# A change to a kernel

A Trainium2 kernel in Tile. Each change is traced through the code before it is run; then its result is given, and at the end why.

## The inputs

From the reference program:

~~~python
kernel_name = 'mk_adj_ffn_d1_adj_256_4eeb09'
def setup_inputs(seed: int = 0):
    np.random.seed(seed)
    _w = jnp.asarray
    def _rec_inputs():
        import jax
        import jax.numpy as jnp
        _gk = jax.random.key(seed)
        x = -0.001003 + 1 * jax.random.normal(jax.random.fold_in(_gk, 1), (3327, 256), jnp.float32)
        _w = (1.0 + jnp.arange(3327, dtype=jnp.float32)) ** -0.5
        _w = _w / _w.mean()
        _pij = jnp.clip(0.00240457 * _w[:, None] * _w[None, :], 0.0, 1.0)
        _a = jax.random.uniform(jax.random.fold_in(_gk, 2), (3327, 3327)) < _pij
        _a = jnp.logical_or(_a, jnp.eye(3327, dtype=bool))
        _af = _a.astype(jnp.float32)
        adj = _af
        return x, adj
    x, adj = _rec_inputs()
    def _L0_gnn_setup():
        import jax, jax.numpy as jnp
        import numpy as np
        N = 6144
        H = 4
        D = 64
        IN_F = 256
        OUT_F = 256
        ALPHA = 0.2
        LN_EPS = 1e-05
        ADJ_P = 0.005
        key = jax.random.key(seed)
        k1, k2, k3, k4 = jax.random.split(key, 4)
        x = jax.random.normal(k1, (N, IN_F), dtype=jnp.float32)
        u = jax.random.uniform(k2, (N, N))
        adj = (u < ADJ_P).astype(jnp.float32)
        adj = jnp.maximum(adj, jnp.eye(N, dtype=jnp.float32))
        lim_W = 1.414 * np.sqrt(6.0 / (IN_F + OUT_F))
        W = jax.random.uniform(k3, (IN_F, OUT_F), minval=-lim_W, maxval=lim_W, dtype=jnp.float32)
        lim_a = 1.414 * np.sqrt(6.0 / (2 * D + 1))
        a = jax.random.uniform(k4, (2 * D, 1), minval=-lim_a, maxval=lim_a, dtype=jnp.float32)
        gamma = jnp.ones((OUT_F,), dtype=jnp.float32)
        beta = jnp.zeros((OUT_F,), dtype=jnp.float32)
        return {'x': x, 'adj': adj, 'W': W, 'a': a, 'gamma': gamma, 'beta': beta}
    _L0_gnn_all = _L0_gnn_setup()
    _L0_gnn_in = {k: v for k, v in _L0_gnn_all.items() if k in ('W', 'a', 'gamma', 'beta', )}
    del _L0_gnn_all
    def _L0_ffn_setup():
        import jax, jax.numpy as jnp
        import numpy as np
        D_MODEL = 256
        N_EXPERTS = 16
        HIDDEN = 512
        SCALE = 0.02
        key = jax.random.key(seed)
        ks = jax.random.split(key, 5)
        x = jax.random.normal(ks[0], (4, 8192, D_MODEL), dtype=jnp.float32)
        gate_w = jax.random.normal(ks[1], (D_MODEL, N_EXPERTS), dtype=jnp.float32) * SCALE
        gate_b = jnp.zeros((N_EXPERTS,), dtype=jnp.float32)
        w1 = jax.random.normal(ks[2], (N_EXPERTS, D_MODEL, HIDDEN), dtype=jnp.float32) * SCALE
        w2 = jax.random.normal(ks[3], (N_EXPERTS, D_MODEL, HIDDEN), dtype=jnp.float32) * SCALE
        w3 = jax.random.normal(ks[4], (N_EXPERTS, HIDDEN, D_MODEL), dtype=jnp.float32) * SCALE
        return {'x': x, 'gate_w': gate_w, 'gate_b': gate_b, 'w1': w1, 'w2': w2, 'w3': w3}
    _L0_ffn_all = _L0_ffn_setup()
    _L0_ffn_in = {k: v for k, v in _L0_ffn_all.items() if k in ('gate_w', 'gate_b', 'w1', 'w2', 'w3', )}
    del _L0_ffn_all
    return {
        "x": x,
        "adj": adj,
        "L0_gnn_W": _L0_gnn_in["W"],
        "L0_gnn_a": _L0_gnn_in["a"],
        "L0_gnn_gamma": _L0_gnn_in["gamma"],
        "L0_gnn_beta": _L0_gnn_in["beta"],
        "L0_ffn_gate_w": _L0_ffn_in["gate_w"],
        "L0_ffn_gate_b": _L0_ffn_in["gate_b"],
        "L0_ffn_w1": _L0_ffn_in["w1"],
        "L0_ffn_w2": _L0_ffn_in["w2"],
        "L0_ffn_w3": _L0_ffn_in["w3"],
    }
~~~

## The kernel

This version passes the check below.

~~~python
from contextlib import ExitStack
import concourse.bass as bass
import concourse.tile as tile
from concourse import mybir
from concourse._compat import with_exitstack
from concourse.masks import make_identity
F32 = mybir.dt.float32
FR = mybir.dt.float32r
BF = mybir.dt.bfloat16
AF = mybir.ActivationFunctionType
ALU = mybir.AluOpType
AX = mybir.AxisListType
P = 128
N = 3327
NT = 26
NP = NT * P
D = 256
H = 4
DH = 64
NE = 16
HID = 512
KC = D // P
JC = HID // P
GT = 4
GROUPS = [list(range(t, min(t + GT, NT))) for t in range(0, NT, GT)]
NG = len(GROUPS)
ALPHA = 0.2
EPS = 1e-5
NEG = -9000000000000000.0
CAP = 512
CT = CAP // P
PIECES = -(-NP // CAP)
LIST = PIECES * CAP
ROW = D + 4
NONE = float(1 << 20)
I32 = mybir.dt.int32
U32 = mybir.dt.uint32
@with_exitstack
def gnn_moe(ctx: ExitStack, tc: tile.TileContext, x, adj_t, W, a, gamma, beta, gate_w, gate_b, w1, w2, w3, out):
    nc = tc.nc
    const = ctx.enter_context(tc.tile_pool(name="const", bufs=1))
    wpool = ctx.enter_context(tc.tile_pool(name="wpool", bufs=2))
    def row_broadcast(ap, size, name):
        t = const.tile([P, size], F32, name=name)
        nc.scalar.dma_start(t, bass.AP(tensor=ap.tensor, offset=ap.offset, ap=[[0, P], [1, size]]))
        return t
    X = []
    def load_x(g):
        tiles = GROUPS[g]
        xg = const.tile([P, len(tiles), D], F32, name=f"x{g}")
        r0 = tiles[0] * P
        nc.sync.dma_start(xg, x[r0:r0 + len(tiles) * P, :].rearrange("(t p) d -> p t d", p=P))
        X.append(xg)
    load_x(0)
    a_bc = row_broadcast(a, 2 * DH, "a_bc")
    w_sb = const.tile([P, KC, D + H], F32, name="w_sb")
    nc.scalar.dma_start(w_sb[:, :, :D], W.rearrange("(k p) d -> p k d", p=P))
    load_x(1)
    beta_bc = row_broadcast(beta, D, "beta_bc")
    gamma_bc = row_broadcast(gamma, D, "gamma_bc")
    gb_bc = row_broadcast(gate_b, NE, "gb_bc")
    gw_sb = const.tile([P, KC, NE], F32, name="gw_sb")
    nc.scalar.dma_start(gw_sb, gate_w.rearrange("(k p) e -> p k e", p=P))
    ident = const.tile([P, P], F32, name="ident")
    make_identity(nc, ident)
    ones = const.tile([P, P], BF, name="ones")
    nc.vector.memset(ones, 1.0)
    neg_half = const.tile([P, GT], F32, name="neg_half")
    nc.vector.memset(neg_half, -0.5)
    number = const.tile([P, NE], F32, name="number")
    nc.gpsimd.iota(number, pattern=[[1, NE]], base=0, channel_multiplier=0, allow_small_or_imprecise_dtypes=True)
    before = const.tile([P, P], BF, name="before")
    nc.gpsimd.affine_select(before, ones, pattern=[[1, P]], base=0, channel_multiplier=-1,
                            compare_op=ALU.is_gt, fill=0.0)
    token = const.tile([P, NT], I32, name="token")
    nc.gpsimd.iota(token, pattern=[[P, NT]], base=0, channel_multiplier=1)
    base = const.tile([P, NE], F32, name="base")
    nc.gpsimd.iota(base, pattern=[[LIST, NE]], base=0, channel_multiplier=0, allow_small_or_imprecise_dtypes=True)
    column = const.tile([P, P], F32, name="column")
    nc.gpsimd.iota(column, pattern=[[1, P]], base=0, channel_multiplier=0, allow_small_or_imprecise_dtypes=True)
    piece = const.tile([P, NE, CT], F32, name="piece")
    nc.gpsimd.iota(piece, pattern=[[LIST // P, NE], [1, CT]], base=0, channel_multiplier=0,
                   allow_small_or_imprecise_dtypes=True)
    code = const.tile([P, NT], F32, name="code")
    nc.gpsimd.iota(code, pattern=[[P, NT]], base=1, channel_multiplier=1, allow_small_or_imprecise_dtypes=True)
    listed = const.tile([P, NE, CT], F32, name="listed")
    nc.vector.memset(listed, 0.0)
    index = const.tile([P, NE, CT], I32, name="index")
    where = const.tile([P, NT, 2], I32, name="where")
    tot = const.tile([P, NE], BF, name="tot")
    nc.vector.memset(tot, 0.0)
    chunks = const.tile([P, NE], I32, name="chunks")
    more = const.tile([P, 1], I32, name="more")
    a_sum = const.tile([P, DH], F32, name="a_sum")
    nc.vector.tensor_add(a_sum, a_bc[:, :DH], a_bc[:, DH:])
    normed = tc.dram_tile([NP, ROW], F32, name="normed")
    WE = {}
    def load_expert(e):
        t1 = wpool.tile([P, KC, HID], F32, name="w1e")
        t2 = wpool.tile([P, KC, HID], F32, name="w2e")
        t3 = wpool.tile([P, JC, D], F32, name="w3e")
        nc.sync.dma_start(t1, w1[e].rearrange("(k p) h -> p k h", p=P))
        nc.sync.dma_start(t2, w2[e].rearrange("(k p) h -> p k h", p=P))
        nc.sync.dma_start(t3, w3[e].rearrange("(j p) o -> p j o", p=P))
        WE[e] = (t1, t2, t3)
    with ExitStack() as gnn:
        hpool = gnn.enter_context(tc.tile_pool(name="hpool", bufs=1))
        stage = gnn.enter_context(tc.tile_pool(name="stage", bufs=3))
        masks = gnn.enter_context(tc.tile_pool(name="masks", bufs=3))
        work = gnn.enter_context(tc.tile_pool(name="work", bufs=2))
        tiny = gnn.enter_context(tc.tile_pool(name="tiny", bufs=2))
        ps_agg = gnn.enter_context(tc.tile_pool(name="ps_agg", bufs=4, space=bass.MemoryType.PSUM))
        ps_tr = gnn.enter_context(tc.tile_pool(name="ps_tr", bufs=2, space=bass.MemoryType.PSUM))
        ps_mm = gnn.enter_context(tc.tile_pool(name="ps_mm", bufs=2, space=bass.MemoryType.PSUM))
        def moments(src, T, name):
            mv = tiny.tile([P, GT, 2], F32, name=f"mv_{name}")
            for t in range(T):
                st = tiny.tile([P, 6], F32, name="st", bufs=4)
                nc.vector.bn_stats(st, src[t])
                nc.vector.bn_aggr(mv[:, t, :], st)
            rs = tiny.tile([P, 2, GT], F32, name=f"rs_{name}")
            nc.vector.tensor_scalar(rs[:, 0, :T], mv[:, :T, 1], EPS, None, op0=ALU.add)
            nc.gpsimd.tensor_tensor(rs[:, 0, :T], rs[:, 0, :T], neg_half[:, :T], op=ALU.pow)
            nc.vector.scalar_tensor_tensor(rs[:, 1, :T], mv[:, :T, 0], -1.0, rs[:, 0, :T], op0=ALU.mult, op1=ALU.mult)
            return rs
        def normalize(dst, src, rs, t):
            nc.scalar.activation(dst, src, AF.Identity, bias=rs[:, 1, t:t + 1], scale=rs[:, 0, t:t + 1])
        def transposed(src):
            pt = ps_tr.tile([P, KC, P], F32, name="pt")
            for k in range(KC):
                nc.tensor.transpose(pt[:, k, :], src[:, k * P:(k + 1) * P], ident)
            return pt
        for k in range(KC):
            ha = work.tile([P, H, DH], F32, name="ha", bufs=1)
            nc.vector.tensor_tensor(ha, w_sb[:, k, :D].rearrange("p (h d) -> p h d", h=H),
                                    a_sum[:, None, :].to_broadcast([P, H, DH]), op=ALU.mult)
            nc.vector.tensor_reduce(w_sb[:, k, D:], ha, AX.X, ALU.add)
        HI, LO = [], []
        er = hpool.tile([P, NT, H], F32, name="er")
        total = hpool.tile([P, KC, NT], F32, name="total")
        def h_stage(g):
            tiles = GROUPS[g]
            T = len(tiles)
            hi = hpool.tile([P, T, D + 2], FR, name=f"hi{g}")
            lo = hpool.tile([P, T, D], FR, name=f"lo{g}")
            nc.gpsimd.memset(hi[:, :, D:].bitcast(F32), 1.0)
            rs = moments([X[g][:, t, :] for t in range(T)], T, "x")
            for t in range(T):
                n = tiles[t]
                xn = work.tile([P, D], F32, name="xn")
                normalize(xn, X[g][:, t, :], rs, t)
                pt = transposed(xn)
                xnt = work.tile([P, KC, P], F32, name="xnt")
                for k in range(KC):
                    nc.scalar.activation(xnt[:, k, :], pt[:, k, :], AF.Identity, accum_out=total[:, k, n:n + 1])
                ph = ps_mm.tile([P, D + H], F32, name="ph")
                for k in range(KC):
                    nc.tensor.matmul(ph, xnt[:, k, :], w_sb[:, k, :], start=(k == 0), stop=(k == KC - 1))
                nc.scalar.copy(hi[:, t, :D], ph[:, :D])
                nc.vector.tensor_tensor(lo[:, t, :], ph[:, :D], hi[:, t, :D].bitcast(F32), op=ALU.subtract)
                nc.vector.tensor_copy(er[:, n, :], ph[:, D:])
            nc.gpsimd.tensor_tensor(X[g], X[g], beta_bc[:, None, :].to_broadcast([P, T, D]), op=ALU.add)
            HI.append(hi)
            LO.append(lo)
        on_off = hpool.tile([P, 2, NT, H], F32, name="on_off")
        csum = hpool.tile([P, D], F32, name="csum")
        def row_terms():
            nc.vector.scalar_tensor_tensor(er, er, ALPHA, er, op0=ALU.mult, op1=ALU.max)
            top = tiny.tile([P, NT, H], F32, name="top", bufs=1)
            nc.vector.tensor_scalar(top, er, NEG, None, op0=ALU.max)
            nc.vector.tensor_tensor(on_off[:, 0], er, top, op=ALU.subtract)
            nc.vector.tensor_scalar(on_off[:, 1], top, -1.0, NEG, op0=ALU.mult, op1=ALU.add)
            nc.vector.tensor_scalar(on_off, on_off, -150.0, None, op0=ALU.max)
            nc.scalar.activation(on_off, on_off, AF.Exp)
            sums = tiny.tile([P, KC], F32, name="sums", bufs=1)
            nc.vector.tensor_reduce(sums, total, AX.X, ALU.add)
            wide = work.tile([P, KC, P], F32, name="xnt")
            nc.vector.tensor_copy(wide, sums[:, :, None].to_broadcast([P, KC, P]))
            pc = ps_mm.tile([P, D + H], F32, name="ph")
            for k in range(KC):
                nc.tensor.matmul(pc[:, :D], wide[:, k, :], w_sb[:, k, :D], start=(k == 0), stop=(k == KC - 1))
            nc.scalar.copy(csum, pc[:, :D])
        def finish(g, agg):
            tiles = GROUPS[g]
            T = len(tiles)
            def heads(ap):
                return ap[:, :, None].to_broadcast([P, T, H])
            deg = heads(agg[:, :T, D])
            c = tiny.tile([P, 2, T, H], F32, name=f"c{T}")
            den = tiny.tile([P, 2, T, H], F32, name=f"den{T}")
            for i, kind in enumerate((float(N), 0.0)):
                nc.vector.scalar_tensor_tensor(c[:, i], deg, kind, on_off[:, i, tiles[0]:tiles[0] + T, :],
                                               op0=ALU.is_equal, op1=ALU.max)
            nc.vector.tensor_tensor(den[:, 0], c[:, 0], deg, op=ALU.mult)
            nc.vector.scalar_tensor_tensor(den[:, 1], deg, float(N), c[:, 1], op0=ALU.subtract, op1=ALU.mult)
            nc.vector.tensor_sub(den[:, 0], den[:, 0], den[:, 1])
            nc.vector.reciprocal(den[:, 1], den[:, 0])
            nc.vector.tensor_sub(c[:, 0], c[:, 0], c[:, 1])
            nc.vector.tensor_mul(c, c, den[:, 1:2].to_broadcast([P, 2, T, H]))
            hp = work.tile([P, GT, D], F32, name="hp")
            for t in range(T):
                for h in range(H):
                    nc.scalar.mul(hp[:, t, h * DH:(h + 1) * DH], csum[:, h * DH:(h + 1) * DH], c[:, 1, t, h:h + 1])
            yield
            wide = [P, T * H, DH]
            hv = hp[:, :T, :].rearrange("p t (h d) -> p (t h) d", h=H)
            av = agg[:, :T, :D]
            for t in range(T):
                at = agg[:, t, :D].rearrange("p (h d) -> p h d", h=H)
                nc.vector.tensor_tensor(at, at, c[:, 0, t, :, None].to_broadcast([P, H, DH]), op=ALU.mult)
            nc.vector.tensor_add(hp[:, :T, :], hp[:, :T, :], av)
            rs = moments([hp[:, t, :] for t in range(T)], T, "hp")
            yield
            for t in range(T):
                normalize(hp[:, t, :], hp[:, t, :], rs, t)
            nc.vector.tensor_tensor(hp[:, :T, :], hp[:, :T, :], gamma_bc[:, None, :].to_broadcast([P, T, D]), op=ALU.mult)
            nc.vector.tensor_add(X[g], X[g], hp[:, :T, :])
            r0 = tiles[0] * P
            nc.sync.dma_start(out[r0:r0 + T * P, :].rearrange("(t p) d -> p t d", p=P), X[g])
            yield
            rs = moments([X[g][:, t, :] for t in range(T)], T, "x1")
            yield
            pay = work.tile([P, GT, ROW], F32, name="pay")
            xt = work.tile([P, GT, KC, P], F32, name="xt", bufs=1)
            for t in range(T):
                normalize(pay[:, t, :D], X[g][:, t, :], rs, t)
            yield
            for t in range(T):
                pt = transposed(pay[:, t, :D])
                nc.scalar.copy(xt[:, t], pt)
            yield
            pl = ps_mm.tile([P, D + H], F32, name="ph")
            for t in range(T):
                for k in range(KC):
                    nc.tensor.matmul(pl[:, t * NE:(t + 1) * NE], xt[:, t, k, :], gw_sb[:, k, :],
                                     start=(k == 0), stop=(k == KC - 1))
            lg = tiny.tile([P, T, NE], F32, name=f"lg{T}")
            nc.vector.tensor_tensor(lg, pl[:, :T * NE].rearrange("p (t e) -> p t e", e=NE),
                                    gb_bc[:, None, :].to_broadcast([P, T, NE]), op=ALU.add)
            best = tiny.tile([P, T, 8], F32, name=f"best{T}")
            who = tiny.tile([P, T, 8], U32, name=f"who{T}")
            for t in range(T):
                nc.vector.max(best[:, t, :], lg[:, t, :])
                nc.vector.max_index(who[:, t, :], best[:, t, :], lg[:, t, :])
            names = pay[:, :T, D + 2:D + 4]
            nc.vector.tensor_copy(names, who[:, :, :2])
            hot = tiny.tile([P, T, 2, NE], F32, name=f"hot{T}")
            both = tiny.tile([P, T, NE], BF, name=f"both{T}")
            nc.vector.tensor_tensor(hot, number[:, None, None, :].to_broadcast([P, T, 2, NE]),
                                    names[:, :, :, None].to_broadcast([P, T, 2, NE]), op=ALU.is_equal)
            nc.vector.tensor_add(both, hot[:, :, 0, :], hot[:, :, 1, :])
            yield
            pl = ps_mm.tile([P, D + H], F32, name="ph")
            bv = both.rearrange("p t e -> p (t e)")
            nc.tensor.matmul(pl[:, :T * NE], before, bv, start=True, stop=False)
            for s in range(1, T):
                nc.tensor.matmul(pl[:, s * NE:T * NE], ones, bv[:, :(T - s) * NE], start=False, stop=False)
            nc.tensor.matmul(pl[:, :T * NE], ones, tot[:, None, :].to_broadcast([P, T, NE]), start=False, stop=True)
            more_tot = tiny.tile([P, NE], F32, name="more_tot")
            nc.vector.tensor_reduce(more_tot, both.rearrange("p t e -> p e t"), AX.X, ALU.add)
            nc.vector.tensor_add(tot, tot, more_tot)
            gap = tiny.tile([P, 2, T], F32, name=f"gap{T}")
            nc.vector.tensor_sub(gap[:, 0], best[:, :, 1], best[:, :, 0])
            nc.scalar.activation(gap[:, 0], gap[:, 0], AF.Exp)
            nc.vector.tensor_scalar(gap[:, 1], gap[:, 0], 1.0, None, op0=ALU.add)
            nc.vector.reciprocal(pay[:, :T, D], gap[:, 1])
            nc.vector.tensor_mul(pay[:, :T, D + 1], pay[:, :T, D], gap[:, 0])
            nc.sync.dma_start(normed[r0:r0 + T * P, :].rearrange("(t p) d -> p t d", p=P), pay[:, :T, :])
            at = tiny.tile([P, T, NE], F32, name=f"at{T}")
            to = tiny.tile([P, T, 2], F32, name=f"to{T}")
            split = tiny.tile([P, 2, T, 2], I32, name=f"split{T}")
            cr = tiny.tile([P, 2, T, 2], F32, name=f"cr{T}")
            nc.vector.tensor_tensor(at, pl[:, :T * NE].rearrange("p (t e) -> p t e", e=NE),
                                    base[:, None, :].to_broadcast([P, T, NE]), op=ALU.add)
            nc.vector.tensor_tensor(hot, hot, at[:, :, None, :].to_broadcast([P, T, 2, NE]), op=ALU.mult)
            nc.vector.tensor_reduce(to, hot, AX.X, ALU.add)
            toi = where[:, tiles[0]:tiles[0] + T, :]
            nc.vector.tensor_copy(toi, to)
            nc.vector.tensor_single_scalar(split[:, 0], toi, P - 1, op=ALU.bitwise_and)
            nc.vector.tensor_single_scalar(split[:, 1], toi, 7, op=ALU.logical_shift_right)
            nc.vector.tensor_copy(cr, split)
            hc = work.tile([P, 2 * GT, P], FR, name="hc", bufs=1)
            hr = work.tile([P, 2 * GT, NE * CT], FR, name="hr", bufs=1)
            for i in range(2 * T):
                t, k = divmod(i, 2)
                nc.vector.tensor_scalar(hc[:, i, :], column, cr[:, 0, t, k:k + 1], None, op0=ALU.is_equal)
                nc.vector.tensor_scalar(hr[:, i, :], piece.rearrange("p e t -> p (e t)"), cr[:, 1, t, k:k + 1],
                                        code[:, tiles[t]:tiles[t] + 1], op0=ALU.is_equal, op1=ALU.mult)
            yield
            pl = ps_mm.tile([P, D + H], F32, name="ph")
            for i in range(2 * T):
                nc.tensor.matmul(pl[:, :NE * CT], hc[:, i, :], hr[:, i, :], start=(i == 0), stop=(i == 2 * T - 1))
            nc.vector.tensor_add(listed, listed, pl[:, :NE * CT].rearrange("p (e t) -> p e t", t=CT))
        STEPS = [(g, mg) for g in range(NG) for mg in range(NG)]
        MK = {}
        def mask(step):
            g, mg = STEPS[step]
            T, c0, ms = len(GROUPS[g]), GROUPS[g][0] * P, GROUPS[mg]
            M = len(ms)
            sg = stage.tile([P, GT, GT * P], F32, name="sg")
            mk = masks.tile([P, GT, GT * P], FR, name="mk")
            nc.sync.dma_start(
                sg[:, :M, :T * P],
                adj_t[ms[0] * P:(ms[0] + M) * P, c0:c0 + T * P].rearrange("(m p) c -> p m c", p=P))
            nc.vector.tensor_scalar(mk[:, :M, :T * P], sg[:, :M, :T * P], 0.0, None, op0=ALU.is_gt)
            MK[step] = mk
        DUE = [0, 6, 28, 46, 58, 100, 112, 138, 168]
        now = 0
        pending = []
        def proceed(until):
            while pending and pending[0][0] <= until:
                _, g, i, pieces = pending.pop(0)
                next(pieces, None)
        def begin_finish(g, agg):
            pieces = finish(g, agg)
            pending.extend((now + due, g, i, pieces) for i, due in enumerate(DUE))
            pending.sort(key=lambda p: p[:3])
        h_stage(0)
        mask(0)
        for step, (g, mg) in enumerate(STEPS):
            T, M = len(GROUPS[g]), len(GROUPS[mg])
            if g == 0 and mg + 1 < NG:
                if mg + 2 < NG:
                    load_x(mg + 2)
                h_stage(mg + 1)
            if step + 1 < len(STEPS):
                mask(step + 1)
            if mg == 0:
                pa = [ps_agg.tile([P, D + 2], F32, name="pa") for _ in range(T)]
                agg = work.tile([P, GT, D + 1], F32, name="agg")
            mk = MK.pop(step)
            order = [(m, t) for t in range(T) for m in range(M)] if mg in (0, NG - 1) else \
                [(m, t) for m in range(M) for t in range(T)]
            for m, t in order:
                proceed(now)
                first, last = mg == 0 and m == 0, mg == NG - 1 and m == M - 1
                lhs = mk[:, m, t * P:(t + 1) * P]
                nc.tensor.matmul(pa[t], lhs, HI[mg][:, m, :], start=first, stop=False)
                nc.tensor.matmul(pa[t][:, :D], lhs, LO[mg][:, m, :], start=False, stop=last)
                now += 1
                if last:
                    nc.scalar.copy(agg[:, t, :], pa[t][:, :D + 1])
            if mg == NG - 1:
                if g == 0:
                    row_terms()
                begin_finish(g, agg)
                if g in (2, 3):
                    load_expert(g - 2)
        proceed(now + max(DUE))
        empty = tiny.tile([P, NE, CT], F32, name="empty", bufs=1)
        nc.vector.tensor_scalar(empty, listed, 0.0, NONE, op0=ALU.is_equal, op1=ALU.mult)
        nc.vector.scalar_tensor_tensor(index, listed, -1.0, empty, op0=ALU.add, op1=ALU.add)
        pl = ps_mm.tile([P, D + H], F32, name="ph")
        nc.tensor.matmul(pl[:, :NE], ones, tot, start=True, stop=True)
        count = tiny.tile([P, NE], F32, name="count", bufs=1)
        nc.vector.tensor_copy(count, pl[:, :NE])
        full = tiny.tile([P, NE, PIECES], F32, name="full", bufs=1)
        edge = tiny.tile([P, PIECES], F32, name="edge", bufs=1)
        nch = tiny.tile([P, NE], F32, name="nch", bufs=1)
        mxc = tiny.tile([P, 1], F32, name="mxc", bufs=1)
        nc.gpsimd.iota(edge, pattern=[[CAP, PIECES]], base=0, channel_multiplier=0,
                       allow_small_or_imprecise_dtypes=True)
        nc.vector.tensor_tensor(full, count[:, :, None].to_broadcast([P, NE, PIECES]),
                                edge[:, None, :].to_broadcast([P, NE, PIECES]), op=ALU.is_gt)
        nc.vector.tensor_reduce(nch, full, AX.X, ALU.add)
        nc.vector.tensor_scalar(nch, nch, 1.0, None, op0=ALU.max)
        nc.vector.tensor_copy(chunks, nch)
        nc.vector.tensor_reduce(mxc, nch, AX.X, ALU.max)
        nc.vector.tensor_copy(more, mxc)
    with ExitStack() as ffn:
        keep = ffn.enter_context(tc.tile_pool(name="keep", bufs=1))
        XE = [keep.tile([P, CT, ROW], F32, name=f"xe{i}") for i in range(3)]
        for xe in XE:
            nc.gpsimd.memset(xe, 0.0)
        inp = ffn.enter_context(tc.tile_pool(name="inp", bufs=2))
        small = ffn.enter_context(tc.tile_pool(name="small", bufs=3))
        hidden = ffn.enter_context(tc.tile_pool(name="hidden", bufs=2))
        gates = ffn.enter_context(tc.tile_pool(name="gates", bufs=3))
        ps_h = ffn.enter_context(tc.tile_pool(name="ps_h", bufs=2, space=bass.MemoryType.PSUM))
        ps_y = ffn.enter_context(tc.tile_pool(name="ps_y", bufs=2, space=bass.MemoryType.PSUM))
        ps_t = ffn.enter_context(tc.tile_pool(name="ps_t", bufs=2, space=bass.MemoryType.PSUM))
        def at_rows(idx, t):
            return bass.IndirectOffsetOnAxis(ap=idx[:, t:t + 1], axis=0)
        def fetch(xe, idx, name):
            for t in range(CT):
                nc.gpsimd.indirect_dma_start(out=xe[:, t, :], out_offset=None, in_=normed, in_offset=at_rows(idx, t),
                                             bounds_check=NP - 1, oob_is_err=False)
            hit = small.tile([P, CT, 2], F32, name="hit")
            weight = small.tile([P, CT], F32, name="weight")
            nc.vector.scalar_tensor_tensor(hit, xe[:, :, D + 2:], name, xe[:, :, D:D + 2],
                                           op0=ALU.is_equal, op1=ALU.mult)
            nc.vector.tensor_reduce(weight, hit, AX.X, ALU.add)
            return xe, idx, weight
        def turned(xe):
            xt = inp.tile([P, KC, CAP], F32, name="xte")
            for k in range(KC):
                pt = ps_t.tile([P, CAP], F32, name="pt")
                for t in range(CT):
                    nc.tensor.transpose(pt[:, t * P:(t + 1) * P], xe[:, t, k * P:(k + 1) * P], ident)
                nc.scalar.copy(xt[:, k, :], pt)
            return xt
        def up(w, xt):
            t1, t2, _ = w
            hid = hidden.tile([P, JC, CAP], F32, name="hid")
            for j in range(JC):
                p1 = ps_h.tile([P, CAP], F32, name="p1")
                p2 = ps_h.tile([P, CAP], F32, name="p2")
                for p, wt in ((p1, t1), (p2, t2)):
                    for k in range(KC):
                        nc.tensor.matmul(p, wt[:, k, j * P:(j + 1) * P], xt[:, k, :],
                                         start=(k == 0), stop=(k == KC - 1))
                s = gates.tile([P, CAP], F32, name="s")
                nc.scalar.activation(s, p1, AF.Silu)
                nc.vector.tensor_mul(hid[:, j, :], s, p2)
            return hid
        def down(w, hid, idx, weight):
            done = []
            for t in range(CT):
                py = ps_y.tile([P, D], F32, name="py")
                for j in range(JC):
                    nc.tensor.matmul(py, hid[:, j, t * P:(t + 1) * P], w[2][:, j, :],
                                     start=(j == 0), stop=(j == JC - 1))
                y = gates.tile([P, D], F32, name="y", bufs=6)
                nc.vector.tensor_scalar(y, py, weight[:, t:t + 1], None, op0=ALU.mult)
                i = nc.gpsimd.indirect_dma_start(out=out, out_offset=at_rows(idx, t), in_=y, in_offset=None,
                                                 bounds_check=NP - 1, oob_is_err=False, compute_op=ALU.add)
                for earlier in done:
                    tc.declare_no_dep(i.ins, earlier.ins, reason="rows of different tokens")
                done.append(i)
        def begin(e):
            return fetch(XE[e % 3], index[:, e, :], float(e))
        ready = {e: begin(e) for e in range(2)}
        xt = turned(ready[0][0])
        for e in range(NE):
            hid = up(WE[e], xt)
            if 0 < e < NE - 1:
                load_expert(e + 1)
            if e + 2 < NE:
                ready[e + 2] = begin(e + 2)
            if e + 1 < NE:
                xt = turned(ready[e + 1][0])
            down(WE[e], hid, *ready.pop(e)[1:])
        many = nc.values_load(more[0:1, 0:1], min_val=1, max_val=PIECES)
        with tc.If(many > 1):
            lists = tc.dram_tile([NE * LIST, 1], I32, name="lists")
            blank = keep.tile([P, NE * LIST // P], I32, name="blank")
            nc.gpsimd.memset(blank, 1 << 20)
            nc.sync.dma_start(lists.rearrange("(p q) c -> p (q c)", p=P), blank)
            scattered = []
            for n in range(NT):
                for k in range(2):
                    i = nc.gpsimd.indirect_dma_start(
                        out=lists, out_offset=bass.IndirectOffsetOnAxis(ap=where[:, n, k:k + 1], axis=0),
                        in_=token[:, n:n + 1], in_offset=None)
                    for earlier in scattered:
                        tc.declare_no_dep(i.ins, earlier.ins, reason="different places")
                    scattered.append(i)
            with tc.For_i(0, NE) as e:
                w = (wpool.tile([P, KC, HID], F32, name="w1e"), wpool.tile([P, KC, HID], F32, name="w2e"),
                     wpool.tile([P, JC, D], F32, name="w3e"))
                nc.sync.dma_start(w[0], w1[bass.ds(e, 1)].rearrange("o (k p) h -> p (o k) h", p=P))
                nc.sync.dma_start(w[1], w2[bass.ds(e, 1)].rearrange("o (k p) h -> p (o k) h", p=P))
                nc.sync.dma_start(w[2], w3[bass.ds(e, 1)].rearrange("o (j p) d -> p (o j) d", p=P))
                n = nc.values_load(chunks[0:1, bass.ds(e, 1)], min_val=1, max_val=PIECES)
                with tc.For_i(1, n) as i:
                    idx = small.tile([P, CT], I32, name="idx")
                    nc.sync.dma_start(idx, lists[bass.ds(e * LIST + i * CAP, CAP)].rearrange("(t p) c -> p (t c)", p=P))
                    xe, idx, weight = fetch(XE[0], idx, number[:, bass.ds(e, 1)])
                    down(w, up(w, turned(xe)), idx, weight)
_PRE = "L0_"
_INS = ["gnn_W", "gnn_a", "gnn_gamma", "gnn_beta", "ffn_gate_w", "ffn_gate_b", "ffn_w1", "ffn_w2", "ffn_w3"]
def kernel(**inputs):
    import numpy as np
    import concourse.bacc as bacc
    from concourse.bass_utils import run_bass_kernel_spmd
    x = np.zeros((NP, D), np.float32)
    x[:N] = np.asarray(inputs["x"])
    adj_t = np.zeros((NP, NP), np.float32)
    adj_t[:N, :N] = np.asarray(inputs["adj"]).T
    host = {"x": x, "adj_t": adj_t}
    for name in _INS:
        host[name] = np.ascontiguousarray(inputs[_PRE + name])
    nc = bacc.Bacc("TRN2", target_bir_lowering=False, num_devices=1)
    arrays, args = {}, []
    for name, v in host.items():
        arrays[f"in_{name}"] = v
        args.append(nc.dram_tensor(f"in_{name}", v.shape, mybir.dt.from_np(v.dtype), kind="ExternalInput").ap())
    args.append(nc.dram_tensor("out_0", (NP, D), F32, kind="ExternalOutput").ap())
    with tile.TileContext(nc) as tc:
        gnn_moe(tc, *args)
    r = run_bass_kernel_spmd(nc, [arrays], core_ids=[0])
    return r.results[0]["out_0"][:N]
~~~

## The check

Each version is built for the chip and then run in the instruction-level simulator with its race detector on. The run must end, and the outputs must be finite and agree with the reference within bounds. A version can fail by a data race, a semaphore race, a deadlock, NaN or inf, wrong values, a read of memory that it has not written, or a refusal by the build. The simulator fills memory that was never written with NaN and refuses most reads of bytes that still belong to an earlier tile. Tile gives a tile its slot at its first write; tiles of one tag take their slots in the order in which the code first writes them, while other ready work may be reordered; a deadlock over slots is found when the kernel is built.

## Change 1, to the kernel above

~~~diff
--- before.py
+++ after.py
@@ -29,6 +29,7 @@
 NEG = -9000000000000000.0
 CAP = 512
 CT = CAP // P
+WIDTHS = [384, 416, 448, 480, 512]
 PIECES = -(-NP // CAP)
 LIST = PIECES * CAP
 ROW = D + 4
@@ -91,6 +92,7 @@
     nc.vector.memset(tot, 0.0)
     chunks = const.tile([P, NE], I32, name="chunks")
     more = const.tile([P, 1], I32, name="more")
+    width = const.tile([P, 2, NE], I32, name="width")
     a_sum = const.tile([P, DH], F32, name="a_sum")
     nc.vector.tensor_add(a_sum, a_bc[:, :DH], a_bc[:, DH:])
     normed = tc.dram_tile([NP, ROW], F32, name="normed")
@@ -354,6 +356,16 @@
         nc.tensor.matmul(pl[:, :NE], ones, tot, start=True, stop=True)
         count = tiny.tile([P, NE], F32, name="count", bufs=1)
         nc.vector.tensor_copy(count, pl[:, :NE])
+        bounds = tiny.tile([P, len(WIDTHS) - 1], F32, name="bounds", bufs=1)
+        over = tiny.tile([P, NE, len(WIDTHS) - 1], F32, name="over", bufs=1)
+        widthf = tiny.tile([P, 2, NE], F32, name="widthf", bufs=1)
+        nc.gpsimd.iota(bounds, pattern=[[WIDTHS[1] - WIDTHS[0], len(WIDTHS) - 1]], base=WIDTHS[0], channel_multiplier=0,
+                       allow_small_or_imprecise_dtypes=True)
+        nc.vector.tensor_tensor(over, count[:, :, None].to_broadcast([P, NE, len(WIDTHS) - 1]),
+                                bounds[:, None, :].to_broadcast([P, NE, len(WIDTHS) - 1]), op=ALU.is_gt)
+        nc.vector.tensor_reduce(widthf[:, 0], over, AX.X, ALU.add)
+        nc.vector.tensor_scalar(widthf[:, 1], count, float(CAP - P), None, op0=ALU.is_gt)
+        nc.vector.tensor_copy(width, widthf)
         full = tiny.tile([P, NE, PIECES], F32, name="full", bufs=1)
         edge = tiny.tile([P, PIECES], F32, name="edge", bufs=1)
         nch = tiny.tile([P, NE], F32, name="nch", bufs=1)
@@ -376,8 +388,7 @@
         small = ffn.enter_context(tc.tile_pool(name="small", bufs=3))
         hidden = ffn.enter_context(tc.tile_pool(name="hidden", bufs=2))
         gates = ffn.enter_context(tc.tile_pool(name="gates", bufs=3))
-        ps_h = ffn.enter_context(tc.tile_pool(name="ps_h", bufs=2, space=bass.MemoryType.PSUM))
-        ps_y = ffn.enter_context(tc.tile_pool(name="ps_y", bufs=2, space=bass.MemoryType.PSUM))
+        sums = ffn.enter_context(tc.tile_pool(name="sums", bufs=1, space=bass.MemoryType.PSUM))
         ps_t = ffn.enter_context(tc.tile_pool(name="ps_t", bufs=2, space=bass.MemoryType.PSUM))
         def at_rows(idx, t):
             return bass.IndirectOffsetOnAxis(ap=idx[:, t:t + 1], axis=0)
@@ -399,27 +410,38 @@
                     nc.tensor.transpose(pt[:, t * P:(t + 1) * P], xe[:, t, k * P:(k + 1) * P], ident)
                 nc.scalar.copy(xt[:, k, :], pt)
             return xt
-        def up(w, xt):
+        P1, P2, PY = ([sums.tile([P, size], F32, name=f"{name}{i}") for i in range(2)]
+                      for name, size in (("p1", CAP), ("p2", CAP), ("py", D)))
+        for p in P1 + P2 + PY:
+            nc.vector.memset(p, 0.0)
+        def arms(choice, n):
+            if choice is None:
+                yield n - 1
+            else:
+                yield from tc.Switch({mybir.EngineType.PE: choice}, n)
+        def up(w, xt, choice=None):
             t1, t2, _ = w
             hid = hidden.tile([P, JC, CAP], F32, name="hid")
             for j in range(JC):
-                p1 = ps_h.tile([P, CAP], F32, name="p1")
-                p2 = ps_h.tile([P, CAP], F32, name="p2")
-                for p, wt in ((p1, t1), (p2, t2)):
-                    for k in range(KC):
-                        nc.tensor.matmul(p, wt[:, k, j * P:(j + 1) * P], xt[:, k, :],
-                                         start=(k == 0), stop=(k == KC - 1))
+                p1, p2 = P1[j % 2], P2[j % 2]
+                for case in arms(choice, len(WIDTHS)):
+                    cols = WIDTHS[case]
+                    for p, wt in ((p1, t1), (p2, t2)):
+                        for k in range(KC):
+                            nc.tensor.matmul(p[:, :cols], wt[:, k, j * P:(j + 1) * P], xt[:, k, :cols],
+                                             start=(k == 0), stop=(k == KC - 1))
                 s = gates.tile([P, CAP], F32, name="s")
                 nc.scalar.activation(s, p1, AF.Silu)
                 nc.vector.tensor_mul(hid[:, j, :], s, p2)
             return hid
-        def down(w, hid, idx, weight):
+        def down(w, hid, idx, weight, choice=None):
             done = []
             for t in range(CT):
-                py = ps_y.tile([P, D], F32, name="py")
-                for j in range(JC):
-                    nc.tensor.matmul(py, hid[:, j, t * P:(t + 1) * P], w[2][:, j, :],
-                                     start=(j == 0), stop=(j == JC - 1))
+                py = PY[t % 2]
+                for case in arms(choice if t == CT - 1 else None, 2):
+                    for j in range(JC if case else 0):
+                        nc.tensor.matmul(py, hid[:, j, t * P:(t + 1) * P], w[2][:, j, :],
+                                         start=(j == 0), stop=(j == JC - 1))
                 y = gates.tile([P, D], F32, name="y", bufs=6)
                 nc.vector.tensor_scalar(y, py, weight[:, t:t + 1], None, op0=ALU.mult)
                 i = nc.gpsimd.indirect_dma_start(out=out, out_offset=at_rows(idx, t), in_=y, in_offset=None,
@@ -429,17 +451,19 @@
                 done.append(i)
         def begin(e):
             return fetch(XE[e % 3], index[:, e, :], float(e))
+        def choice(i, e, top):
+            return nc.tensor.value_load(width[0:1, i, e:e + 1], min_val=0, max_val=top)
         ready = {e: begin(e) for e in range(2)}
         xt = turned(ready[0][0])
         for e in range(NE):
-            hid = up(WE[e], xt)
+            hid = up(WE[e], xt, choice(0, e, len(WIDTHS) - 1))
             if 0 < e < NE - 1:
                 load_expert(e + 1)
             if e + 2 < NE:
                 ready[e + 2] = begin(e + 2)
             if e + 1 < NE:
                 xt = turned(ready[e + 1][0])
-            down(WE[e], hid, *ready.pop(e)[1:])
+            down(WE[e], hid, *ready.pop(e)[1:], choice(1, e, 1))
         many = nc.values_load(more[0:1, 0:1], min_val=1, max_val=PIECES)
         with tc.If(many > 1):
             lists = tc.dram_tile([NE * LIST, 1], I32, name="lists")
~~~

### Trace

1. The diff, hunk by hunk.
 - `WIDTHS`: five column counts, 384 to 512.
 - `width` in `const`: [P,2,NE] I32, 128 bytes.
 - `bounds`, `over`, `widthf` in `tiny` with `bufs=1`: written by iota, `tensor_tensor`, `tensor_reduce`, `tensor_scalar`; then copied to `width`.
 - `ps_h` and `ps_y` go; a PSUM pool `sums` comes with `bufs=1`.
 - Six fixed PSUM tiles `P1`, `P2`, `PY`, zeroed by VectorE; a helper `arms` around `tc.Switch` on PE.
 - `up` writes `p[:, :cols]`; `down` may skip its last token tile.
 - `choice` loads a PE register from `width`, twice an expert.

2. Are the width codes right? `bounds` has step 416-384=32, base 384 and four entries: 384, 416, 448, 480. `over` is count > bound. Count 384 gives code 0 and 384 columns; 385 gives 1 and 416; 416 gives 1; 417 gives 2 and 448; 481 or more gives 4 and 512. The columns always cover min(count, 512). `widthf[:, 1]` is count > `CAP - P` = 384, so 0 or 1. Codes lie in 0..4 and 0..1, the limits given to `value_load`.

3. Who writes the new operands first? iota writes all of `bounds`; `tensor_tensor` writes all of `over` ([P,16,4]); the reduce writes half 0 of `widthf`, the scalar op half 1; `tensor_copy(width, widthf)` writes every byte of `width` as int32 from small exact integers. `count` comes from a matmul of `ones` and `tot`, so every partition, partition 0 included, has the totals. `width[0:1, i, e:e+1]` is one int32 on partition 0. All are tile accesses, so the read on PE is tracked behind the VectorE write.

4. Is there SBUF space in the first phase? The sum is close, so in bytes, each tile rounded up to 32.
 - `const`: X 26624; `a_bc` 512; `w_sb` 2080; beta and gamma 2048; the rest 3648 with `width`: 34912.
 - `wpool`: 3×4096×2 = 24576. Running 59488.
 - `hpool`: hi 26848, lo 26624, er 416, total 224, on_off 832, csum 1024: 55968. Running 115456.
 - `stage` and `masks`: 24576 each. Running 164608.
 - `work`: 1024+2048+2048+8192+8256+8320+4096+4096+2048 = 40128. Running 204736.
 - `tiny`: about 7616 before, plus 32+256+128: 8032. Total 212768.
 The Trainium skill (SBUF page) gives 224 KiB less 16 KiB of scratch, 212992. The sum stays just under. Small reserved constants, if any, are not in the printed lines, so this stays a risk of refusal, not a finding.

5. Second-phase space: the gnn pools are closed by then. `const` and `wpool` 59488, `keep` 12480 plus 1792, `inp` 8192, `hidden` 16384, `gates` 6144+6144, `small` little. Ample.

6. PSUM: `sums` has six names, one buffer each, one 2 KiB bank each (p1 and p2 at 512 fp32 fill a bank; py uses 1 KiB, padded). With `ps_t` at two, that is eight of eight. The first `memset` of each reuses banks of the closed gnn pools; Tile carries that release. In `sums` each bank holds one tile, so a `start=True` clearing written-bits of the bank harms no neighbour.

7. Are unwritten PSUM columns read? `nc.scalar.activation(s, p1, AF.Silu)` reads 512 columns while the matmul may write 384. `nc.vector.memset(p, 0.0)` wrote all 512 as fp32, a legal PSUM write. For e=0, j=0, columns 384..511 are 0; at j=2 the same bank still has 0 there; for e=1 after a wider e=0, old finite sums. Silu times a finite number is finite. The k=0 matmul starts on `:cols`, k=1 accumulates on the same columns, so stale columns never receive an add.

8. Do the stale columns reach the output? In `down`, column r of `hid` only feeds row r of its token tile, as it is the matmul's output partition. Rows at or past count have `listed` 0, so `index` = -1 + 1048576, past `bounds_check=NP - 1`, and `oob_is_err=False` drops them. Rows below count are below `cols`. With count 400: 416 columns, tile t=3 is computed, its rows 0..15 are right and 16..127 dropped.

9. The skipped tile: count 384 or less gives `case` 0, `range(0)`, no matmul. `py = PY[1]` holds the t=1 sums; `tensor_scalar` reads finite data, and `weight` for t=3 comes from `xe`, zeroed at first and then finite stale rows. Every index of t=3 is out of bounds, so nothing is added. Values hold.

10. Orders on the fixed tiles: `P1[j % 2]` at j=2 is overwritten after Silu of j=0 has read it, `P2` after the multiply; `PY[0]` at t=2 after the t=0 scale. These are WAR dependencies by access history, across engines and semaphores, with the same two-deep depth as the old pools. They need Tile to treat the matmuls in any arm of a Switch as writers and keep counts equal when an arm is not taken. The lines of `tc.Switch` are not printed; the If description says a conditional is scheduled as a unit. No printed line breaks this.

11. Deadlock? A Switch unit on PE needs `xt`, the weights and `hid`, all produced by earlier code. In the iteration for e, `load_expert(e + 1)` needs the slots of e-1, whose last reader `down(e-1)` comes earlier. `turned(e+1)` needs an `inp` slot freed by `up(e-1)`. No later instruction is needed by an earlier unit. The empty arm gives nothing to wait on but the join.

12. Names: `sums` in `row_terms` is local; `choice` as a parameter hides the function only inside `up`, `down` and `arms`. In `For_i` the calls omit it, so `arms(None, n)` yields n-1: 512 columns and full `down`. `xe` and the fixed PSUM tiles in that loop are tiles written outside it; the back edge is a full barrier. The matmul widths 416, 448 and 480 are at most 512, legal. The register loads on PE, two an expert, are consumed soon after; register pressure is not visible in the printed lines.

13. Weighing: values close on the drop of out-of-bounds indices. The riskiest new access is the 512-column read of `p1` and `p2` after a narrower write, closed by `nc.vector.memset(p, 0.0)`. What remains is the small space margin and the handling of an untaken arm, both possible rather than shown. The forecast is a pass, with a build refusal over space as the next likeliest end.

Verdict before the run: it passes the check (chance of passing: 74 in 100).

### Result

The version passed the check. It also gave the right result on a Trainium2 chip.

## Why change 1 passed

A near version read memory that it had not written, or went out of bounds:

~~~text
RuntimeError: Attempt to read data for psum tensor p1_3604 (id: 136) accessed memory that's potentially conflicting with
  - p1_3537 (line 417, id: 128)
~~~

From that version to this one:

~~~diff
--- before.py
+++ after.py
@@ -389,6 +389,5 @@
         hidden = ffn.enter_context(tc.tile_pool(name="hidden", bufs=2))
         gates = ffn.enter_context(tc.tile_pool(name="gates", bufs=3))
-        ps_h = ffn.enter_context(tc.tile_pool(name="ps_h", bufs=2, space=bass.MemoryType.PSUM))
-        ps_y = ffn.enter_context(tc.tile_pool(name="ps_y", bufs=2, space=bass.MemoryType.PSUM))
+        sums = ffn.enter_context(tc.tile_pool(name="sums", bufs=1, space=bass.MemoryType.PSUM))
         ps_t = ffn.enter_context(tc.tile_pool(name="ps_t", bufs=2, space=bass.MemoryType.PSUM))
         def at_rows(idx, t):
@@ -412,8 +411,8 @@
                 nc.scalar.copy(xt[:, k, :], pt)
             return xt
-        for pool, names in ((ps_h, (("p1", CAP), ("p2", CAP))), (ps_y, (("py", D),))):
-            for name, size in names:
-                for _ in range(2):
-                    nc.vector.memset(pool.tile([P, size], F32, name=name), 0.0)
+        P1, P2, PY = ([sums.tile([P, size], F32, name=f"{name}{i}") for i in range(2)]
+                      for name, size in (("p1", CAP), ("p2", CAP), ("py", D)))
+        for p in P1 + P2 + PY:
+            nc.vector.memset(p, 0.0)
         def arms(choice, n):
             if choice is None:
@@ -425,6 +424,5 @@
             hid = hidden.tile([P, JC, CAP], F32, name="hid")
             for j in range(JC):
-                p1 = ps_h.tile([P, CAP], F32, name="p1")
-                p2 = ps_h.tile([P, CAP], F32, name="p2")
+                p1, p2 = P1[j % 2], P2[j % 2]
                 for case in arms(choice, len(WIDTHS)):
                     cols = WIDTHS[case]
@@ -440,5 +438,5 @@
             done = []
             for t in range(CT):
-                py = ps_y.tile([P, D], F32, name="py")
+                py = PY[t % 2]
                 for case in arms(choice if t == CT - 1 else None, 2):
                     for j in range(JC if case else 0):
~~~

The easiest place to break is the read after a narrower write. With 384 from `WIDTHS`, the matmul writes `p[:, :cols]`, while `nc.scalar.activation(s, p1, AF.Silu)` and the multiply by `p2` still read all 512 columns. For a last token tile that is skipped, `py` gets no matmul at all and `tensor_scalar` still reads it.

Two things keep these reads legal. `nc.vector.memset(p, 0.0)` writes every column of the six tiles, and `p1, p2 = P1[j % 2], P2[j % 2]` and `py = PY[t % 2]` go on using those same tiles. Each unwritten column therefore holds zeros or an old finite sum of the tile being read.

The near version zeroed the slots too, but through throwaway tiles, and then took new ones by `ps_h.tile([P, CAP], F32, name="p1")`. Its message names a read of `p1_3604` that meets bytes of `p1_3537`, another tile named `p1`; line 417, counted from the hunk header `-412,8`, is the `nc.vector.memset(pool.tile(` line of the near version, so that is one of the zeroed tiles. The rule comes from the check: most reads of bytes that still belong to an earlier tile are refused, so for these reads zeros written under another tile do not count.

Values hold because column r of `hid` feeds only row r of its token tile, and rows past the count have an index that `bounds_check=NP - 1` drops.

The trace in hindsight. The forecast was right. Step 7 decided it, with steps 8 and 9 for the values; it closed the read by the `memset`, though the near version had a `memset` as well and failed. The other half, that `P1`, `P2` and `PY` are the very tiles later read, stands in steps 1, 6 and 10 but is not joined to step 7. The space sum recounts to 212768, just below the limit of about 208 KiB, and the build settles that doubt. Step 10 rested on the unprinted `tc.Switch` and step 12 left register pressure open; the simulator run passed with both, and the chip run gave the right result. Whether every arm was taken in those runs is not shown.

To carry over. When a change writes fewer columns of a PSUM tile, or skips its writer, while the readers stay full width, check that the initial zeros were written to the very tile object that is read, not to an earlier tile of the same slot.
